# A change to a kernel

A Trainium2 kernel in raw Bass. Each change is traced through the code before it is run; then its result is given, and at the end why.

## The inputs

From the reference program:

~~~python
kernel_name = 'mk_rec_standalone_d1_rec_r8_b88c2e'
~~~

The reference program's inputs, by name, type and shape:

~~~text
r_user: int32 [2048, 1]
r_item: int32 [2048, 3]
r_rec_his: int32 [2048, 200, 3]
L0_rec_table_user: float32 [6250, 64]
L0_rec_table_i1: float32 [1000, 32]
L0_rec_table_i2: float32 [1000, 32]
L0_rec_table_i3: float32 [1000, 32]
L0_rec_w_att1: float32 [36, 384]
L0_rec_b_att1: float32 [36]
L0_rec_w_att2: float32 [1, 36]
L0_rec_b_att2: float32 [1]
L0_rec_w1: float32 [200, 256]
L0_rec_b1: float32 [200]
L0_rec_a1: float32 [200]
L0_rec_g1: float32 [200]
L0_rec_be1: float32 [200]
L0_rec_w2: float32 [80, 200]
L0_rec_b2: float32 [80]
L0_rec_a2: float32 [80]
L0_rec_g2: float32 [80]
L0_rec_be2: float32 [80]
L0_rec_w3: float32 [1, 80]
L0_rec_b3: float32 [1]
~~~

## The kernel

This version passes the check below. Parts that the changes do not touch are left out, as marked.

~~~python
from contextlib import ExitStack
import concourse.bass as bass
from concourse import mybir
F32 = mybir.dt.float32
BF16 = mybir.dt.bfloat16
I32 = mybir.dt.int32
U32 = mybir.dt.uint32
ALU = mybir.AluOpType
ACT = mybir.ActivationFunctionType
AX = mybir.AxisListType
FEAT = (1, 2, 0)
def build(nc, r_user, r_item, r_his, table_user, table_i1, table_i2, table_i3, w_att1, b_att1,
          w_att2, b_att2, w1, b1, a1, g1, be1, w2, b2, a2, g2, be2, w3, b3, out):
    B, HIST, NF = r_his.shape
    V, D = table_i1.shape
    VU, DU = table_user.shape
    HID = w_att1.shape[0]
    H1, H2 = w1.shape[0], w2.shape[0]
    tables = (table_i1, table_i2, table_i3)
    E = NF * D
    EPS = 1e-8
    ROUND = 1.5 * 2.0 ** 23
    POS = HIST // 2
    POSP = 112
    HI, LO = 40, 25
    MID = LO // 2
    FAR = 2.0 ** 100
    HB = 8
    LP = LO + 1
    HJ, U, W = HB + NF * HI, NF * LP, NF * LO
    TILE, HALF = 128, 64
    TILES = B // TILE
    STEPS = 16
    SLOTS = 32
    PER = 16
    RING = 6
    MH = H1 // 2
    ROUNDS = ((0, 4), (4, 8), (8, 12), (12, 16), (16, 19), (19, 22), (22, 25))
    NR = len(ROUNDS)
    assert HI * LO == V and HJ <= 128 and STEPS * 8 == TILE and 2 * POS == HIST
    with ExitStack() as ctx:
        def sb(name, shape, dt=F32):
            return ctx.enter_context(nc.sbuf_tensor(name, shape, dt))
        def pb(name, shape, dt=F32):
            return ctx.enter_context(nc.psum_tensor(name, shape, dt))
        def sem(name):
            return ctx.enter_context(nc.semaphore(name))
# ... lines 48 to 53 left out
        onehot_hi = sb("onehot_hi", [POSP, RING, PER, HJ], BF16)
# ... lines 55 to 75 left out
        identf = sb("identf", [128, 128])
        identb = sb("identb", [128, 128], BF16)
        minus_identb = sb("minus_identb", [128, 128], BF16)
        table_blk = sb("table_blk", [HJ, LO, NF, D])
        tableT = sb("tableT", [E + 1, LO, HJ])
# ... lines 81 to 93 left out
        mapq = sb("mapq", [E + 1, E + 1])
        vcol = sb("vcol", [E, 2])
# ... lines 96 to 98 left out
        w1_rows = weights_flat[0:MH, 0:2 * (2 * E + DU)].rearrange("p (m k) -> p m k", m=2)
        wa = weights_flat[0:HID, 2048:2048 + 4 * E].rearrange("p (a j e) -> p a j e", a=4, j=NF)
        wd = weights_flat[0:HID + 1, 2560:2560 + E + 1]
        w2col = weights_flat[0:HID + 1, 2688:2688 + E + 1]
        w1T = sb("w1T", [E, 3, 2, MH])
        w2_rows = weights_flat[0:H2, 1024:1024 + H1]
        w2T = sb("w2T", [MH, 2, H2])
        w3T = sb("w3T", [H2, 1])
        par1 = sb("par1", [MH, 4, 2])
        par2 = sb("par2", [H2, 4])
        b3s = sb("b3s", [1, 1])
        x1_tile = sb("x1_tile", [MH, 2, TILE])
        x1_rows = nc.dram_tensor("x1_rows", [MH, 2, B], F32).ap()
# ... lines 112 to 115 left out
        x1 = scores_flat[0:MH, 0:4 * B].bitcast(F32).rearrange("p (m b) -> p m b", m=2)
# ... lines 117 to 126 left out
        weights_in = sem("weights_in")
        tables_in = sem("tables_in")
        small_in = sem("small_in")
# ... lines 130 to 134 left out
        blk_zero = sem("blk_zero")
        const_ready = sem("const_ready")
        pool_step = sem("pool_step")
        attw_ready = sem("attw_ready")
        vcol_ready = sem("vcol_ready")
        mapq_ready = sem("mapq_ready")
# ... lines 141 to 148 left out
        rim_zero = sem("rim_zero")
        x1_out = sem("x1_out")
        x1_in = sem("x1_in")
# ... lines 152 to 164 left out
        scoretab_in = [sem(f"scoretab_in{c}") for c in range(5)]
# ... lines 166 to 169 left out
        task_copied = sem("task_copied")
# ... lines 171 to 182 left out
        def hi_first(j):
            return HB + j * HI
        def ring_slot(n):
            return n % 5 if n < STEPS - 1 else RING - 1
        def sums_before(k, n):
            return 2 * k - (8 if 5 <= n < STEPS - 1 else 10 if n < 5 else 2 * STEPS - 2)
        def ring_used(k, n):
            return not isinstance(k, int) or sums_before(k, n) > 0
        prologue = (["attw"] + [("tableT", i) for i in range(7)] + [("digit", 1, 0), ("digit", 0, 0), "item", "query",
                                                                    "w1T", "w1uT", "w2T"])
        DIGITS0 = prologue.index(("digit", 0, 0)) + 1
        ITEM0 = prologue.index("item") + 1
        QUERY0 = prologue.index("query") + 1
        def bank(seq):
            b = sel[:, seq % 4, :] if isinstance(seq, int) and seq < len(prologue) else misc[:, :]
            return b, b.bitcast(BF16)
        def split_bank(first, r):
            banks = [acc[:, :], misc[:, :], wsum_ps[:, 0, :]] + [sel[:, i, :] for i in range(4)]
            n = ROUNDS[r][1] - ROUNDS[r][0]
            return (banks[r] if first else acc[:, :])[:, 0:n * TILE].rearrange("p (b l) -> p b l", l=n)
        FIN = ["finish", "layer1"]
        PARTS = 7
        FIN_SLOT = 9
        EVERY = {0: "item", 1: "query", 2: ("digit", 1, 1), 3: ("digit", 0, 1), FIN_SLOT + PARTS - 1: "finish",
                 FIN_SLOT + PARTS: "layer1", 19: "userT", 20: ("digit", 1, 0), 21: ("digit", 0, 0)}
        IN_FIRST = {s: w for s, w in EVERY.items() if w not in FIN}
        IN_LAST = {s: w for s, w in EVERY.items() if w not in ("item", "query", ("digit", 1, 0), ("digit", 0, 0))}
        def tasks_of(t):
            if isinstance(t, int) and t == 0:
                return IN_FIRST
            return IN_LAST if isinstance(t, int) and t == TILES - 1 else EVERY
        def tasks_start(t):
            if isinstance(t, int) and t == 0:
                return len(prologue)
            return (t - 1) * len(EVERY) + (len(prologue) + len(IN_FIRST))
        def task_before(t, slot):
            return tasks_start(t) + sorted(tasks_of(t)).index(slot)
        LAST_FIN = tasks_start(TILES - 1) + len(IN_LAST)
        ROWS = (0, 16, 32, 64, 96, 128)
        CHUNKS = len(ROWS) - 1
# ... lines 223 to 226 left out
        SPLIT_DONE = 3 * NR
        LAG = 5
        AHEAD = 2
        N_SMALL = 2 * NF + 1 + 3 + 8
        EARLY = 3
        RUN = 7
        assert (TILES - 2) % RUN == 0
        ctx.enter_context(nc.allow_non_contiguous_dma(reason="a few hundred weights and ids, loaded once"))
        block = ctx.enter_context(nc.Block())
        @block.sync
        def _(sp):
            def await_ge(signal, value):
                sp.wait_ge(signal, value)
                if not isinstance(value, int):
                    sp.sem_inc(sp_passed, 1)
            his_rows = r_his.rearrange("b (c l) f -> (b c) (l f)", c=2)
            sp.dma_start(raw[:, :], his_rows[0:2 * HALF, :]).then_inc(raw_in, 16)
            sp.dma_start(item_ids[:, :, :], r_item.rearrange("(t p) f -> p t f", p=TILE)).then_inc(item_ids_in, 16)
            wsrc = w_att1.rearrange("h (a f e) -> h a f e", a=4, f=NF)
            for j in range(NF):
                sp.dma_start(wa[:, :, j, :], wsrc[:, :, FEAT[j], :]).then_inc(weights_in, 16)
            sp.wait_ge(attw_ready, 1)
            sp.dma_start(w2col[0:HID, E:E + 1], w_att2.rearrange("o h -> h o")).then_inc(weights_in, 16)
            sp.dma_start(wd[0:HID, E:E + 1], b_att1.rearrange("(h o) -> h o", o=1)).then_inc(weights_in, 16)
            sp.dma_start(wd[HID:HID + 1, E:E + 1], b_att2.rearrange("(h o) -> h o", o=1)).then_inc(weights_in, 16)
            sp.wait_ge(blk_zero, 1)
            for j in range(NF):
                src = tables[FEAT[j]]
                sp.dma_start(table_blk[hi_first(j):hi_first(j) + HI, :, j, :],
                             src.rearrange("(h l) e -> h l e", l=LO)).then_inc(tables_in, 16)
            sp.wait_ge(far_made, 3)
            for j in range(NF):
                sp.dma_start(far[0:1, j, :], far_rows[:, 0, :]).then_inc(far_in, 16)
                sp.dma_start(far[1 + 2 * j:2 + 2 * j, j, :], far_rows[:, 1, :]).then_inc(far_in, 16)
                sp.dma_start(far[2 + 2 * j:3 + 2 * j, j, :], far_rows[:, 2, :]).then_inc(far_in, 16)
            def load_rows(h):
                await_ge(digits_b_ready, 2 * h)
                sp.dma_start(raw[:, :], his_rows[bass.ds(h * 2 * HALF, 2 * HALF), :]).then_inc(raw_in, 16)
            def turn_hi(t, n):
                k = t * STEPS + n
                await_ge(hi_ready, k + 1)
                await_ge(lo_rows_ready, k + 1)
                if not (isinstance(k, int) and k < 4):
                    await_ge(sel_full, 2 * k - 6)
                sp.dma_start(hiT[:, n % 4, 0:PER * POSP].rearrange("p (g l) -> p g l", g=PER),
                             onehot_hi[:, ring_slot(n), :, :].rearrange("p g h -> p (g h)"), transpose=True
                             ).then_inc(hiT_in[n % 4], 16)
            def place_scores(t, c):
                await_ge(split_copied, SPLIT_DONE * (t + 1))
                b0, b1 = ROWS[c], ROWS[c + 1]
                if isinstance(t, int) and t == 0:
                    sp.wait_ge(scoretab_zero, b0 // HALF + 1)
                else:
                    await_ge(sel_full, SLOTS * t - (SLOTS - b1 // 4))
                hb, rows = b0 // HALF, slice(b0 % HALF, b0 % HALF + b1 - b0)
                for j in range(NF):
                    r = slice(hi_first(j), hi_first(j) + HI)
                    sp.dma_start(scoretab[r, hb, j, rows, :, :].rearrange("p b k v -> p (b k v)"),
                                 scores_b[r, b0:b1, :, :].rearrange("p b k v -> p (b k v)")
                                 ).then_inc(scoretab_in[c], 16)
            def keep_x1(t):
                await_ge(task_copied, task_before(t + 1, FIN_SLOT + PARTS) + 1)
                sp.dma_start(x1_rows[:, :, bass.ds(t * TILE, TILE)], x1_tile[:, :, :]).then_inc(x1_out, 16)
            def tile(t, last=False):
                for n in range(STEPS):
# ... lines 292 to 297 left out
                    if n < 2:
                        place_scores(t, 3 + n)
                    if n in (2, 9) and not last:
                        load_rows(2 * t + 2 + n // 9)
                    if n == 11 and not last and not (isinstance(t, int) and t == 0):
                        keep_x1(t - 1)
                    if n == 11 and last:
                        sp.wait_ge(x1_out, 16 * (TILES - 2))
                        sp.wait_ge(scoretab_in[CHUNKS - 1], TILES * NF * 16)
                        sp.dma_start(x1[:, :, 0:(TILES - 2) * TILE], x1_rows[:, :, 0:(TILES - 2) * TILE]).then_inc(x1_in, 16)
                    if n >= 14 and not last:
                        place_scores(t + 1, n - 13)
            load_rows(1)
            for n in range(AHEAD):
                turn_hi(0, n)
            for c in range(3):
                place_scores(0, c)
            tile(0)
            with sp.Fori(1, TILES - 1) as t:
                tile(t)
            tile(TILES - 1, last=True)
            sp.wait_ge(head_copied, 8)
            sp.dma_start(out.rearrange("(o b) -> o b", o=1), probs).then_inc(out_done, 16)
            sp.wait_ge(out_done, 16)
        @block.gpsimd
        def _(pool):
            n_step = [0]
            def await_ge(signal, value):
                pool.wait_ge(signal, value)
                if not isinstance(value, int):
                    pool.sem_inc(pool_passed, 1)
            def chain(ins):
                n_step[0] += 1
                ins.then_inc(pool_step, 1)
                pool.wait_ge(pool_step, n_step[0])
            def copy_item_ids(t, made):
                pool.tensor_copy(ids_now[:, 0:NF], ids_u[:, bass.ds(t, 1), 0:NF].rearrange("p o f -> p (o f)")
                                 ).then_inc(ids_ready, 1)
                await_ge(ids_ready, made)
            def gather_items(features):
                for j in features:
                    pool.indirect_dma_start(out=item_rows[:, j, :], out_offset=None, in_=tables[FEAT[j]],
                                            in_offset=bass.IndirectOffsetOnAxis(ap=ids_now[:, j:j + 1], axis=0)
                                            ).then_inc(item_rows_in, 16)
            def gather_users(t, made):
                pool.tensor_copy(ids_now[:, NF:NF + 1], ids_u[:, bass.ds(t, 1), NF:NF + 1].rearrange("p o f -> p (o f)")
                                 ).then_inc(ids_ready, 1)
                await_ge(ids_ready, made)
                pool.indirect_dma_start(out=user_rows[:, :], out_offset=None, in_=table_user,
                                        in_offset=bass.IndirectOffsetOnAxis(ap=ids_now[:, NF:NF + 1], axis=0)
                                        ).then_inc(user_rows_in, 16)
            def split(t, n):
                k = t * STEPS + n
                p2 = n % 2
                def twice(ap):
                    return ap.unsqueeze(2).to_broadcast([POS, PER, 2])
# ... lines 354 to 368 left out
                pool.tensor_tensor(parts[:, p2, :, 2, :], twice(score_r[:, :]), parts[:, p2, :, 1, :], ALU.subtract
                                   ).then_inc(parts_ready, 1)
            def step(t, n, last=False):
                split(t, n)
                if n == 1 and not last:
                    await_ge(task_full, task_before(t, 0) + 1)
                    copy_item_ids(t + 2, 2 * t + 3)
                    gather_items((0,))
                if n == 2 and not last:
                    gather_items((1, 2))
                if n == 3:
                    if not (isinstance(t, int) and t == 0):
                        await_ge(task_full, tasks_start(t) - 2)
                    gather_users(t, 2 * t + (3 if last else 4))
# ... lines 383 to 421 left out
        def _(pe):
            def await_ge(signal, value):
                pe.wait_ge(signal, value)
                if not isinstance(value, int):
                    pe.sem_inc(pe_passed, 1)
            def hi_columns(s4, g):
                return onehot_hi[0:POS, s4, g, :]
            def read_scores(t, s):
                k = t * SLOTS + s
                if s % 2 == 0:
                    pe.wait_ge(hiT_in[s // 2 % 4], 16 * (t * (STEPS // 4) + s // 8 + 1))
                if 4 * s in ROWS:
                    pe.wait_ge(scoretab_in[ROWS.index(4 * s)], (t + 1) * (NF * 16))
                if not (isinstance(k, int) and k < 2):
                    pe.wait_ge(score_ready, k - 1)
                for c in range(8):
                    b = (s % 16) * 4 + c // 2
                    o = sel[:, 2 * (s % 2) + c // 4, (c % 4) * W:(c % 4 + 1) * W].rearrange("p (j v) -> p j v", j=NF)
                    g = (s % 2) * 8 + c
                    rows = hiT[0:HJ, s // 2 % 4, g * POSP:g * POSP + 128]
                    for i in range(3):
                        mm = pe.matmul(o, rows, scoretab[0:HJ, s // 16, :, b, i, :],
                                       start=(i == 0), stop=(i == 2))
                mm.then_inc(sel_full, 1)
# ... lines 446 to 475 left out
            def task(what, seq, t, part=0, parts_n=1):
                def share(items):
                    return items[part * len(items) // parts_n:(part + 1) * len(items) // parts_n]
# ... lines 479 to 486 left out
                if name == "attw":
                    await_ge(attw_ready, 3)
                    pe.matmul(misc[0:E, 0:1], wa[:, 0, :, :].rearrange("p j e -> p (j e)"), w2col[0:HID, E:E + 1],
                              start=True, stop=True)
# ... lines 491 to 499 left out
                elif name == "w1T":
                    await_ge(small_in, 16 * N_SMALL)
                    for m in range(2):
                        for g in range(2):
# ... lines 504 to 524 left out
                elif name == "query":
                    if isinstance(t, int) and t == 0:
                        await_ge(mapq_ready, 1)
                    mm = pe.matmul(misc[0:E + 1, 0:TILE], mapq[:, :], item_now[:, :], start=True, stop=True)
                elif name == "finish":
# ... lines 530 to 546 left out
                        mm = pe.matmul(o, w1T[0:DU, 2, m, :], userT[:, :], start=False, stop=True)
                if part == parts_n - 1:
                    mm.then_inc(task_full, 1)
            def slot(t, s, last=False):
                read_scores(t, s)
                here = tasks_of(t)
                if FIN_SLOT <= s < FIN_SLOT + PARTS:
                    end = FIN_SLOT + PARTS - 1
                    if end in here:
                        task("finish", task_before(t, end), t - 1, s - FIN_SLOT, PARTS)
                elif s in here:
                    what = here[s]
                    of = t
                    if what in ("item", "query", ("digit", 1, 0), ("digit", 0, 0)):
                        of = t + 1
                    elif what == "layer1":
                        of = t - 1
                    task(what, task_before(t, s), of)
                if s >= LAG:
                    add_scores(t, s - LAG)
                elif not (isinstance(t, int) and t == 0):
                    add_scores(t - 1, s - LAG + SLOTS)
                if s in split_at and not last:
                    r, piece = split_at[s]
                    if r == 0 and piece == "first":
                        await_ge(task_copied, task_before(t, 1) + 1)
                    split_piece(r, piece, SPLIT_DONE * (t + 1) + (3 * r + (piece if piece in (1, 2) else 0)))
            pe.wait_ge(const_ready, 1)
            for seq, what in enumerate(prologue):
                task(what, seq, 0)
            for stage in range(3):
                for r in range(NR):
                    if stage == 0 and r == 0:
                        await_ge(task_copied, QUERY0)
                    if stage == 0 and r == 3:
                        await_ge(task_copied, len(prologue))
                    if stage == 1 and r == 0:
                        pe.wait_ge(const_ready, 2)
                    split_piece(r, stage if stage else "all", NR * (stage - 1) + r + 1 if stage else 0, first=True)
            pe.wait_ge(split_copied, 3 * NR)
# ... lines 587 to 605 left out
                pe.wait_ge(y_ready, 8 + q + 1)
                pe.wait_ge(head_copied, 4)
                pe.matmul(sel[0:1, q, :], w3T[:, :], norm2[:, q * 512:(q + 1) * 512],
                          start=True, stop=True).then_inc(head_full, 1)
        @block.scalar
        def _(act):
            act.dma_start(user_ids[:, :], r_user.rearrange("(t p) o -> p (t o)", p=TILE)).then_inc(user_ids_in, 16)
            n_small = 0
            for g in range(2):
                for j in range(NF):
                    act.dma_start(w1_rows[:, :, g * E + j * D:g * E + (j + 1) * D],
                                  w1.rearrange("(m p) k -> p m k", m=2)[:, :, g * E + FEAT[j] * D:g * E + (FEAT[j] + 1) * D]
                                  ).then_inc(small_in, 16)
                    n_small += 1
            act.dma_start(w1_rows[:, :, 2 * E:2 * E + DU], w1.rearrange("(m p) k -> p m k", m=2)[:, :, 2 * E:2 * E + DU]
                          ).then_inc(small_in, 16)
            act.dma_start(w2_rows, w2).then_inc(small_in, 16)
            act.dma_start(w3T[:, :], w3.rearrange("o h -> h o")).then_inc(small_in, 16)
            act.dma_start(b3s[:, :], b3.rearrange("(o h) -> o h", o=1)).then_inc(small_in, 16)
            n_small += 4
            for i, v in enumerate((b1, a1, g1, be1)):
                act.dma_start(par1[:, i, :], v.rearrange("(m p) -> p m", m=2)).then_inc(small_in, 16)
                n_small += 1
            for i, v in enumerate((b2, a2, g2, be2)):
                act.dma_start(par2[:, i:i + 1], v.rearrange("(p o) -> p o", o=1)).then_inc(small_in, 16)
                n_small += 1
            assert n_small == N_SMALL
            def copy_sums(t, s):
                act.wait_ge(wsum_full, t * SLOTS + s + 1)
                k = t * 4 + s // 8
                if s % 8 == 0 and not (isinstance(k, int) and k < 2):
                    act.wait_ge(weightsum_in, NF * 16 * (k - 1))
                act.activation(wsum_ring[:, (s // 8) % 2, :, 4 * (s % 8):4 * (s % 8) + 4]
                               .rearrange("p u b -> p b u"),
                               wsum_ps[:, s % 2, 0:4 * W].rearrange("p (b u) -> p b u", b=4), ACT.Copy
                               ).then_inc(wsum_copied, 1)
            def split_copy(r, stage, full, first=False):
                act.wait_ge(split_full, full)
                act.activation(scores_b[:, :, stage, slice(*ROUNDS[r])], split_bank(first, r), ACT.Copy
                               ).then_inc(split_copied, 1)
            def task(what, seq, t):
                misc, misc_b = bank(seq)
                act.wait_ge(task_full, seq + 1)
                name = what if isinstance(what, str) else what[0]
                if name == "attw":
                    act.activation(vcol[:, :], misc[0:E, 0:2], ACT.Copy).then_inc(vcol_ready, 1)
                    act.activation(mapq[0:E, E:E + 1], misc[0:E, 0:1], ACT.Copy)
                    ins = act.activation(mapq[E:E + 1, :], misc[E:E + 1, 2:E + 3], ACT.Copy)
                elif name == "tableT":
                    i = what[1]
                    w = min(4, LO - 4 * i)
                    ins = act.activation(tableT[0:E, 4 * i:4 * i + w, :].rearrange("p l h -> p (l h)"),
                                         misc[0:E, 0:w * HJ], ACT.Copy)
                elif name == "w1T":
                    ins = act.activation(w1T[:, 0:2, :, :].rearrange("p g m h -> p (g m h)"), misc[0:E, 0:4 * MH], ACT.Copy)
                elif name == "w1uT":
                    ins = act.activation(w1T[0:DU, 2, :, :].rearrange("p m h -> p (m h)"), misc[0:DU, 0:2 * MH], ACT.Copy)
                elif name == "w2T":
                    ins = act.activation(w2T[:, :, :].rearrange("p m h -> p (m h)"), misc[0:MH, 0:2 * H2], ACT.Copy)
                elif name == "digit":
                    kind, hb = what[1], what[2]
                    if not (isinstance(t, int) and t == 0):
                        if kind == 1:
                            act.wait_ge(hi_ready, (t - 1) * STEPS + 8 * hb + 8)
                        else:
                            act.wait_ge(lo_ready, (t - 1) * STEPS + 8 * hb + 8)
                    src = misc_b[0:POS, 0:2 * NF * HALF]
                    ins = act.activation(digits[:, hb, kind, :, :, :].rearrange("p g j d -> p j g d"),
                                         src.rearrange("p (j g) -> p j g", j=NF).unsqueeze(3)
                                         .to_broadcast([POS, NF, 2 * HALF, 2]), ACT.Copy)
                elif name == "item":
                    if not (isinstance(t, int) and t <= 1):
                        act.activation(item_prev[:, :], item_last[:, :], ACT.Copy).then_inc(item_kept, 1)
                        act.wait_ge(item_kept, 2 * t - 2)
                    if not (isinstance(t, int) and t == 0):
                        act.activation(item_last[:, :], item_now[0:E, :], ACT.Copy).then_inc(item_kept, 1)
                        act.wait_ge(item_kept, 2 * t - 1)
                    ins = act.activation(item_now[0:E, :], misc[0:E, 0:TILE], ACT.Copy)
                elif name == "query":
                    ins = act.activation(queryT[:, :], misc[0:E + 1, 0:TILE], ACT.Copy)
                elif name == "finish":
                    ins = act.activation(browseT[:, :], misc[0:E, 0:TILE], ACT.Copy)
                elif name == "userT":
                    ins = act.activation(userT[:, :], misc[0:DU, 0:TILE], ACT.Copy)
                elif name == "layer1":
                    direct = isinstance(t, int) and t >= TILES - 2
                    if direct:
                        act.wait_ge(scoretab_in[CHUNKS - 1], TILES * NF * 16)
                    for m in range(2):
                        o = x1[:, m, t * TILE:(t + 1) * TILE] if direct else x1_tile[:, m, :]
                        ins = act.activation(o, misc[0:MH, m * TILE:(m + 1) * TILE], ACT.Identity, bias=par1[:, 0, m:m + 1])
                ins.then_inc(task_copied, 1)
            def collect_sums(t, w, j):
                k = 4 * t + w
                if j == 0:
                    act.wait_ge(wsum_copied, 8 * k + 8)
                    if not (isinstance(k, int) and k < 1):
                        act.wait_ge(weightsum_in, NF * 16 * k)
                    if w == 0 and not (isinstance(t, int) and t == 0):
                        act.wait_ge(task_full, task_before(t, FIN_SLOT + PARTS - 1) + 1)
                r = slice(hi_first(j) if j else 0, hi_first(j) + HI)
                act.dma_start(weightsum[r, w, :, :].rearrange("p l b -> p (l b)"),
                              wsum_ring[r, w % 2, j * LO:(j + 1) * LO, :].rearrange("p l b -> p (l b)")
                              ).then_inc(weightsum_in, 16)
            def scale_raw(h):
                act.wait_ge(raw_in, 16 * (h + 1))
                act.activation(raw_f[:, :], raw[:, :], ACT.Identity, bias=offset[:, :], scale=1.0 / LO
                               ).then_inc(raw_f_ready, 1)
            def lo_rows(t, n):
                k = t * STEPS + n
                hb, g0 = n // 8, (n % 8) * PER
                if n in (0, 8):
                    if isinstance(t, int) and t == 0 and n == 0:
                        act.wait_ge(task_copied, DIGITS0)
                    elif n == 0:
                        act.wait_ge(task_copied, tasks_start(t))
                    else:
                        act.wait_ge(task_copied, task_before(t, 3) + 1)
                if ring_used(k, n):
                    act.wait_ge(wsum_full, sums_before(k, n))
                low = digits[:, hb, 0, g0:g0 + PER, :, 0]
                rows = onehot_hi[0:POS, ring_slot(n), :, 1:1 + 2 * NF].rearrange("p g (j i) -> p g j i", i=2)
                act.activation(rows[:, :, :, 0], low, ACT.Identity, bias=centre[:, :])
                act.activation(rows[:, :, :, 1], low, ACT.Square, bias=centre[:, :]).then_inc(lo_rows_ready, 1)
            def slot(t, s, last=False):
                here = tasks_of(t)
                if s in here:
                    what = here[s]
                    of = t
                    if what in ("item", "query", ("digit", 1, 0), ("digit", 0, 0)):
                        of = t + 1
                    elif what in FIN:
                        of = t - 1
                    task(what, task_before(t, s), of)
                if s >= LAG:
                    copy_sums(t, s - LAG)
                elif not (isinstance(t, int) and t == 0):
                    copy_sums(t - 1, s - LAG + SLOTS)
                ahead = s // 2 + AHEAD
                if s % 2 == 0 and ahead < STEPS:
                    lo_rows(t, ahead)
                elif s % 2 == 0 and not last:
                    lo_rows(t + 1, ahead - STEPS)
                if s in (4, 5, 6) and not (isinstance(t, int) and t == 0):
                    collect_sums(t - 1, 3, s - 4)
                for w, first in enumerate((16, 20, 28)):
                    if first <= s < first + NF:
                        collect_sums(t, w, s - first)
                if s in (8, 23) and not last:
                    scale_raw(2 * t + 2 + s // 23)
                if s == SLOTS - 2 and not last and not (isinstance(t, int) and t == 0):
                    act.wait_ge(x1_out, 16 * t)
                if s in split_at and split_at[s][1] != "first" and not last:
                    r, piece = split_at[s]
                    stage = piece if piece in (1, 2) else 0
                    if r == 0 and stage == 0:
                        for c in range(CHUNKS):
                            act.wait_ge(scoretab_in[c], (t + 1) * (NF * 16))
                    split_copy(r, stage, SPLIT_DONE * (t + 1) + (3 * r + stage + 1))
            act.wait_ge(bias_ready, 2)
            scale_raw(0)
            act.wait_ge(blk_zero, 2)
            for seq, what in enumerate(prologue[:QUERY0]):
                task(what, seq, 0)
            act.wait_ge(small_in, 16 * N_SMALL)
            for seq in range(QUERY0, len(prologue)):
                task(prologue[seq], seq, 0)
            for n in range(AHEAD):
                lo_rows(0, n)
            scale_raw(1)
            for stage in range(3):
                for r in range(NR):
                    split_copy(r, stage, NR * stage + r + 1, first=True)
# ... lines 779 to 801 left out
            for q in range(4):
                act.wait_ge(head_full, q + 1)
                act.activation(x2[:, q * 512:(q + 1) * 512], sel[0:H2, q, :], ACT.Identity,
                               bias=par2[:, 0:1]).then_inc(head_copied, 1)
            act.wait_ge(dve_tail, 3)
            act.activation(dice[0:H2, 2:3, 1], dice[0:H2, 2:3, 0], ACT.Sqrt).then_inc(root_ready, 1)
# ... lines 808 to 813 left out
            for q in range(4):
                act.wait_ge(head_full, 4 + q + 1)
                act.activation(probs[:, q * 512:(q + 1) * 512], sel[0:1, q, :], ACT.Sigmoid,
                               bias=b3s[:, :]).then_inc(head_copied, 1)
        @block.vector
        def _(dve):
            def onehot_high(t, n):
                k = t * STEPS + n
                hb, g0 = n // 8, (n % 8) * PER
                if n == 0:
                    dve.wait_ge(task_copied, DIGITS0 - 1 if isinstance(t, int) and t == 0 else tasks_start(t) - 1)
                elif n == 8:
                    dve.wait_ge(task_copied, task_before(t, 2) + 1)
                if ring_used(k, n):
                    dve.wait_ge(wsum_full, sums_before(k, n))
                dve.tensor_tensor(onehot_hi[0:POS, ring_slot(n), :, HB:].rearrange("p g (j v d) -> p g j v d", j=NF, d=2),
                                  digits[:, hb, 1, g0:g0 + PER, :, :].unsqueeze(3)
                                  .to_broadcast([POS, PER, NF, HI // 2, 2]),
                                  iota_hi[:, :].rearrange("p (v d) -> p v d", d=2).unsqueeze(1).unsqueeze(1)
                                  .to_broadcast([POS, PER, NF, HI // 2, 2]),
                                  ALU.is_equal).then_inc(hi_ready, 1)
            def onehot_low(t, n):
# ... lines 836 to 839 left out
                elif n == 8:
                    dve.wait_ge(task_copied, task_before(t, 3) + 1)
                if not (isinstance(k, int) and k < 2):
                    dve.wait_ge(scaled_ready, k - 1)
# ... lines 844 to 849 left out
            def pick(t, s):
                k = t * SLOTS + s
                n = s // 2
                g0 = (s % 2) * 8
                dve.wait_ge(sel_full, k + 1)
                dve.tensor_reduce(score_j[:, n % 2, g0:g0 + 8, :].rearrange("p (q c) j -> p q (c j)", q=2),
                                  sel[0:POS, 2 * (s % 2):2 * (s % 2) + 2, 0:4 * W].rearrange("p q (c v) -> p q c v", v=LO),
                                  AX.X, ALU.max).then_inc(score_ready, 1)
            def scale(t, n):
                k = t * STEPS + n
                dve.wait_ge(lo_ready, k + 1)
                dve.wait_ge(parts_ready, k + 1)
                if not (isinstance(k, int) and k < 2):
                    dve.wait_ge(wsum_full, 2 * k - 2)
                ins = dve.tensor_tensor(
                    scaled_lo[:, n % 2, :, :, :].rearrange("p q i (u d) -> p (q i) u d", d=2),
                    onehot_lo[:, n % 2, :, :, :].rearrange("p q j v -> p q (j v)").unsqueeze(2)
                    .to_broadcast([POS, PER, 3, U]).rearrange("p q i (u d) -> p q i u d", d=2),
                    parts[:, n % 2, :, :, :].rearrange("p q i d -> p (q i) d").unsqueeze(2)
                    .to_broadcast([POS, 3 * PER, U // 2, 2]), ALU.mult)
                ins.then_inc(scaled_ready, 1)
            def make_digits(h, op, taken):
                if op == 0:
                    dve.wait_ge(raw_f_ready, h + 1)
                    dve.tensor_scalar(digit_hi[:, :], raw_f[:, :], ROUND, ROUND - 1.0, ALU.add, ALU.subtract
                                      ).then_inc(digit_hi_ready, 1)
                elif op == 1:
                    if not (isinstance(taken, int) and taken == 0):
                        dve.wait_ge(task_full, taken)
                    dve.wait_ge(digit_hi_ready, h + 1)
                    first = raw[:, :].rearrange("p (l f) -> p l f", f=NF)[:, :, 0:1].to_broadcast([2 * HALF, POS, NF])
                    dve.scalar_tensor_tensor(digits_b[:, 1, :].rearrange("p (l f) -> p l f", f=NF), first, 1.0,
                                             digit_hi[:, :].rearrange("p (l f) -> p l f", f=NF), ALU.min, ALU.mult
                                             ).then_inc(digits_b_ready, 1)
                else:
                    dve.scalar_tensor_tensor(digits_b[:, 0, :], digit_hi[:, :], -float(LO), raw[:, :], ALU.mult, ALU.add
                                             ).then_inc(digits_b_ready, 1)
            def step(t, n, last=False):
                pick(t, 2 * n)
                if n + AHEAD < STEPS:
                    onehot_high(t, n + AHEAD)
                elif not last:
                    onehot_high(t + 1, n + AHEAD - STEPS)
                onehot_low(t, n)
                pick(t, 2 * n + 1)
                if 5 <= n <= 7 and not last:
                    make_digits(2 * t + 2, n - 5, task_before(t, 3) + 1)
                if 12 <= n <= 14 and not last:
                    make_digits(2 * t + 3, n - 12, task_before(t, 21) + 1)
                if n > 0:
                    scale(t, n - 1)
                elif not (isinstance(t, int) and t == 0):
                    scale(t - 1, STEPS - 1)
            dve.memset(centre[:, :], float(LO - MID)).then_inc(bias_ready, 1)
            dve.memset(offset[:, :], -float(MID) / LO).then_inc(bias_ready, 1)
            dve.memset(w2col[:, :], 0.0).then_inc(dve_tail_pre, 1)
            dve.memset(wd[:, :], 0.0).then_inc(dve_tail_pre, 1)
            dve.wait_ge(dve_tail_pre, 2)
            dve.memset(w2col[:, E:E + 1], 1.0).then_inc(attw_ready, 1)
            dve.memset(table_blk[:, :, :, :], 0.0).then_inc(blk_zero, 1)
            dve.memset(far[:, :, :], 0.0).then_inc(far_zero, 1)
            dve.wait_ge(far_zero, 1)
            dve.memset(far_rows[:, 2, :], -FAR).then_inc(far_made, 1)
            dve.memset(tableT[E:E + 1, :, :], 0.0).then_inc(dve_tail_pre, 1)
            dve.memset(item_now[E:E + 1, :], 1.0)
            dve.wait_ge(dve_tail_pre, 3)
            dve.memset(tableT[E:E + 1, :, hi_first(NF - 1):HJ], 1.0).then_inc(blk_zero, 1)
            dve.wait_ge(weights_in, (NF + 3) * 16)
            flat = [wa[:, a, :, :].rearrange("p j e -> p (j e)") for a in range(4)]
            dve.tensor_tensor(wd[0:HID, 0:E], flat[1], flat[2], ALU.subtract).then_inc(attw_ready, 1)
            dve.tensor_tensor(flat[0], flat[0], flat[2], ALU.add).then_inc(attw_ready, 1)
            for op in range(3):
                make_digits(0, op, 0)
            dve.memset(onehot_hi[96:POSP, :, :, :], 0.0).then_inc(rim_zero, 1)
            dve.memset(hiT[:, :, PER * POSP:], 0.0).then_inc(dve_tail_pre, 1)
            dve.wait_ge(rim_zero, 1)
            dve.memset(onehot_hi[0:POS, :, :, 0:1], 1.0)
            dve.memset(onehot_hi[0:POS, :, :, HB - 1:HB], 0.0).then_inc(dve_tail_pre, 1)
            dve.wait_ge(vcol_ready, 1)
            dve.wait_ge(const_ready, 2)
            dve.tensor_scalar(mapq[0:E, 0:E], identf[0:E, 0:E], vcol[:, 1:2], None, ALU.mult).then_inc(mapq_ready, 1)
            for hb in range(2):
                dve.memset(scoretab_flat[:, hb * W * 3 * HALF:(hb + 1) * W * 3 * HALF].bitcast(F32), 0.0
                           ).then_inc(scoretab_clear, 1)
            dve.wait_ge(far_in, 3 * NF * 16)
            dve.wait_ge(scoretab_clear, 2)
            for hb in range(2):
                for j in range(NF):
                    ins = dve.tensor_copy(scoretab[0:HB, hb, j, :, 0, :],
                                          far[:, j, :].unsqueeze(1).to_broadcast([HB, HALF, LO]))
                ins.then_inc(scoretab_zero, 1)
            dve.wait_ge(const_ready, 3)
            for n in range(AHEAD):
                onehot_high(0, n)
            for op in range(3):
                make_digits(1, op, DIGITS0)
            for n in range(STEPS):
                step(0, n)
            with dve.Fori(1, TILES - 1) as t:
                for n in range(STEPS):
                    step(t, n)
            for n in range(STEPS):
                step(TILES - 1, n, last=True)
            scale(TILES - 1, STEPS - 1)
            dve.wait_ge(x1_in, 16)
            for m in range(2):
                for q in range(EARLY):
                    dve.bn_stats(stats[0:MH, m, q, :], x1[:, m, q * 512:(q + 1) * 512])
            tail_n = [5]
            def chain(ins):
                tail_n[0] += 1
                ins.then_inc(dve_tail_pre, 1)
                dve.wait_ge(dve_tail_pre, tail_n[0])
            def moments(x, rows, m0, m1, q0):
                for m in range(m0, m1):
                    for q in range(q0, 4):
                        ins = dve.bn_stats(stats[0:rows, m, q, :], x(m)[:, q * 512:(q + 1) * 512])
                chain(ins)
                for m in range(m0, m1):
                    ins = dve.bn_aggr(mv[0:rows, m, :], stats[0:rows, m, :, :].rearrange("p q s -> p (q s)"))
                chain(ins)
                dve.tensor_scalar(dice[0:rows, m0:m1, 0], mv[0:rows, m0:m1, 1], float(B) / (B - 1), EPS,
                                  ALU.mult, ALU.add).then_inc(dve_tail, 1)
            def affine(rows, m0, m1, gamma, beta, alpha):
                d = dice[0:rows, m0:m1, :]
                dve.tensor_scalar(d[:, :, 5], alpha, -1.0, 1.0, ALU.mult, ALU.add)
                chain(dve.reciprocal(d[:, :, 2], d[:, :, 1]))
                chain(dve.tensor_tensor(d[:, :, 3], d[:, :, 2], gamma, ALU.mult))
                chain(dve.tensor_tensor(d[:, :, 6], mv[0:rows, m0:m1, 0], d[:, :, 3], ALU.mult))
                dve.tensor_tensor(d[:, :, 4], beta, d[:, :, 6], ALU.subtract).then_inc(dve_tail, 1)
            dve.wait_ge(task_copied, LAST_FIN + len(FIN))
            moments(lambda m: x1[:, m, :], MH, 0, 2, EARLY)
            dve.wait_ge(root_ready, 1)
            affine(MH, 0, 2, par1[:, 2, :], par1[:, 3, :], par1[:, 1, :])
            for q in range(4):
                for m in range(2):
                    c = slice(q * 512, (q + 1) * 512)
                    dve.wait_ge(gate_ready, 2 * q + m + 1)
                    chain(dve.tensor_scalar(gate1[:, m, c], gate1[:, m, c], dice[0:MH, m, 5:6], par1[:, 1, m:m + 1],
                                            ALU.mult, ALU.add))
                    dve.tensor_tensor(norm1[:, m, c], norm1[:, m, c], gate1[:, m, c], ALU.mult).then_inc(y_ready, 1)
            dve.wait_ge(head_copied, 4)
            moments(lambda m: x2, H2, 2, 3, 0)
            dve.wait_ge(root_ready, 2)
            affine(H2, 2, 3, par2[:, 2:3], par2[:, 3:4], par2[:, 1:2])
            for q in range(4):
                c = slice(q * 512, (q + 1) * 512)
                dve.wait_ge(gate_ready, 8 + q + 1)
                chain(dve.tensor_scalar(gate2[:, c], gate2[:, c], dice[0:H2, 2, 5:6], par2[:, 1:2], ALU.mult, ALU.add))
                dve.tensor_tensor(norm2[:, c], norm2[:, c], gate2[:, c], ALU.mult).then_inc(y_ready, 1)
_INS = ['r_user', 'r_item', 'r_rec_his', 'L0_rec_table_user', 'L0_rec_table_i1', 'L0_rec_table_i2',
        'L0_rec_table_i3', 'L0_rec_w_att1', 'L0_rec_b_att1', 'L0_rec_w_att2', 'L0_rec_b_att2', 'L0_rec_w1',
        'L0_rec_b1', 'L0_rec_a1', 'L0_rec_g1', 'L0_rec_be1', 'L0_rec_w2', 'L0_rec_b2', 'L0_rec_a2',
        'L0_rec_g2', 'L0_rec_be2', 'L0_rec_w3', 'L0_rec_b3']
def kernel(**inputs):
# ... lines 1005 to 1009 left out
    for name in _INS:
        a = np.ascontiguousarray(inputs[name])
        arrays[f"in_{name}_dram"] = a
        args.append(nc.dram_tensor(f"in_{name}_dram", a.shape, mybir.dt.from_np(a.dtype), kind="ExternalInput").ap())
    rows = inputs["r_user"].shape[0]
    out = nc.dram_tensor("out_0_dram", (rows,), F32, kind="ExternalOutput").ap()
# ... lines 1016 to 1019 left out
~~~

## The check

Each version is built for the chip and then run in the instruction-level simulator with its race detector on. The run must end, and the outputs must be finite and agree with the reference within bounds. A version can fail by a data race, a semaphore race, a deadlock, NaN or inf, wrong values, a read of memory that it has not written, or a refusal by the build. The simulator fills memory that was never written with NaN and refuses most reads of bytes that still belong to an earlier tile. The race detector takes semaphore waits and drains, with what follows from them, as order. Queue order serves between TensorE's matmuls and transposes, except in the row-tile case below; on another engine it does not order a compute instruction's write after an earlier compute instruction's read, whatever the distance. It also counts as data races, when nothing orders them, two engines on one PSUM bank and 32-partition quadrant, reads included; two matmuls from different row tiles of one tiling mode into one bank and quadrant; and two Pool instructions in which different Q7 cores both read or both write the same 16 partitions, the cores being counted from each operand's start partition. A wait on an engine's compute instruction covers its earlier compute instructions. Most reads of SBUF or PSUM bytes last written under another tensor's name are refused, padding included.

## Change 1, to the kernel above

~~~diff
--- before.py
+++ after.py
@@ -188,8 +188,7 @@
             return 2 * k - (8 if 5 <= n < STEPS - 1 else 10 if n < 5 else 2 * STEPS - 2)
         def ring_used(k, n):
             return not isinstance(k, int) or sums_before(k, n) > 0
-        prologue = (["attw"] + [("tableT", i) for i in range(7)] + [("digit", 1, 0), ("digit", 0, 0), "item", "query",
-                                                                    "w1T", "w1uT", "w2T"])
+        prologue = ["attw"] + [("tableT", i) for i in range(7)] + ["item", "query", ("digit", 1, 0), ("digit", 0, 0)]
         DIGITS0 = prologue.index(("digit", 0, 0)) + 1
         ITEM0 = prologue.index("item") + 1
         QUERY0 = prologue.index("query") + 1
@@ -206,6 +205,7 @@
         EVERY = {0: "item", 1: "query", 2: ("digit", 1, 1), 3: ("digit", 0, 1), FIN_SLOT + PARTS - 1: "finish",
                  FIN_SLOT + PARTS: "layer1", 19: "userT", 20: ("digit", 1, 0), 21: ("digit", 0, 0)}
         IN_FIRST = {s: w for s, w in EVERY.items() if w not in FIN}
+        IN_FIRST.update({5: "w1T", 6: "w1uT", 8: "w2T"})
         IN_LAST = {s: w for s, w in EVERY.items() if w not in ("item", "query", ("digit", 1, 0), ("digit", 0, 0))}
         def tasks_of(t):
             if isinstance(t, int) and t == 0:
@@ -230,6 +230,7 @@
         N_SMALL = 2 * NF + 1 + 3 + 8
         EARLY = 3
         RUN = 7
+        RELOADS = tuple(range(4, 4 + (TILES - 2) // 2))
         assert (TILES - 2) % RUN == 0
         ctx.enter_context(nc.allow_non_contiguous_dma(reason="a few hundred weights and ids, loaded once"))
         block = ctx.enter_context(nc.Block())
@@ -242,13 +243,6 @@
             his_rows = r_his.rearrange("b (c l) f -> (b c) (l f)", c=2)
             sp.dma_start(raw[:, :], his_rows[0:2 * HALF, :]).then_inc(raw_in, 16)
             sp.dma_start(item_ids[:, :, :], r_item.rearrange("(t p) f -> p t f", p=TILE)).then_inc(item_ids_in, 16)
-            wsrc = w_att1.rearrange("h (a f e) -> h a f e", a=4, f=NF)
-            for j in range(NF):
-                sp.dma_start(wa[:, :, j, :], wsrc[:, :, FEAT[j], :]).then_inc(weights_in, 16)
-            sp.wait_ge(attw_ready, 1)
-            sp.dma_start(w2col[0:HID, E:E + 1], w_att2.rearrange("o h -> h o")).then_inc(weights_in, 16)
-            sp.dma_start(wd[0:HID, E:E + 1], b_att1.rearrange("(h o) -> h o", o=1)).then_inc(weights_in, 16)
-            sp.dma_start(wd[HID:HID + 1, E:E + 1], b_att2.rearrange("(h o) -> h o", o=1)).then_inc(weights_in, 16)
             sp.wait_ge(blk_zero, 1)
             for j in range(NF):
                 src = tables[FEAT[j]]
@@ -301,13 +295,36 @@
                         load_rows(2 * t + 2 + n // 9)
                     if n == 11 and not last and not (isinstance(t, int) and t == 0):
                         keep_x1(t - 1)
-                    if n == 11 and last:
-                        sp.wait_ge(x1_out, 16 * (TILES - 2))
-                        sp.wait_ge(scoretab_in[CHUNKS - 1], TILES * NF * 16)
-                        sp.dma_start(x1[:, :, 0:(TILES - 2) * TILE], x1_rows[:, :, 0:(TILES - 2) * TILE]).then_inc(x1_in, 16)
+                    if n in RELOADS and last:
+                        i = RELOADS.index(n)
+                        if i == 0:
+                            sp.wait_ge(x1_out, 16 * (TILES - 2))
+                            sp.wait_ge(scoretab_in[CHUNKS - 1], TILES * NF * 16)
+                        cols = slice(i * 2 * TILE, (i + 1) * 2 * TILE)
+                        sp.dma_start(x1[:, :, cols], x1_rows[:, :, cols]).then_inc(x1_in, 16)
                     if n >= 14 and not last:
                         place_scores(t + 1, n - 13)
             load_rows(1)
+            n_small = 0
+            for g in range(2):
+                for j in range(NF):
+                    sp.dma_start(w1_rows[:, :, g * E + j * D:g * E + (j + 1) * D],
+                                  w1.rearrange("(m p) k -> p m k", m=2)[:, :, g * E + FEAT[j] * D:g * E + (FEAT[j] + 1) * D]
+                                  ).then_inc(small_in, 16)
+                    n_small += 1
+            sp.dma_start(w1_rows[:, :, 2 * E:2 * E + DU], w1.rearrange("(m p) k -> p m k", m=2)[:, :, 2 * E:2 * E + DU]
+                          ).then_inc(small_in, 16)
+            sp.dma_start(w2_rows, w2).then_inc(small_in, 16)
+            sp.dma_start(w3T[:, :], w3.rearrange("o h -> h o")).then_inc(small_in, 16)
+            sp.dma_start(b3s[:, :], b3.rearrange("(o h) -> o h", o=1)).then_inc(small_in, 16)
+            n_small += 4
+            for i, v in enumerate((b1, a1, g1, be1)):
+                sp.dma_start(par1[:, i, :], v.rearrange("(m p) -> p m", m=2)).then_inc(small_in, 16)
+                n_small += 1
+            for i, v in enumerate((b2, a2, g2, be2)):
+                sp.dma_start(par2[:, i:i + 1], v.rearrange("(p o) -> p o", o=1)).then_inc(small_in, 16)
+                n_small += 1
+            assert n_small == N_SMALL
             for n in range(AHEAD):
                 turn_hi(0, n)
             for c in range(3):
@@ -550,10 +567,9 @@
             def slot(t, s, last=False):
                 read_scores(t, s)
                 here = tasks_of(t)
-                if FIN_SLOT <= s < FIN_SLOT + PARTS:
-                    end = FIN_SLOT + PARTS - 1
-                    if end in here:
-                        task("finish", task_before(t, end), t - 1, s - FIN_SLOT, PARTS)
+                end = FIN_SLOT + PARTS - 1
+                if FIN_SLOT <= s <= end and end in here:
+                    task("finish", task_before(t, end), t - 1, s - FIN_SLOT, PARTS)
                 elif s in here:
                     what = here[s]
                     of = t
@@ -609,27 +625,14 @@
                           start=True, stop=True).then_inc(head_full, 1)
         @block.scalar
         def _(act):
+            wsrc = w_att1.rearrange("h (a f e) -> h a f e", a=4, f=NF)
+            for j in range(NF):
+                act.dma_start(wa[:, :, j, :], wsrc[:, :, FEAT[j], :]).then_inc(weights_in, 16)
+            act.wait_ge(attw_ready, 1)
+            act.dma_start(w2col[0:HID, E:E + 1], w_att2.rearrange("o h -> h o")).then_inc(weights_in, 16)
+            act.dma_start(wd[0:HID, E:E + 1], b_att1.rearrange("(h o) -> h o", o=1)).then_inc(weights_in, 16)
+            act.dma_start(wd[HID:HID + 1, E:E + 1], b_att2.rearrange("(h o) -> h o", o=1)).then_inc(weights_in, 16)
             act.dma_start(user_ids[:, :], r_user.rearrange("(t p) o -> p (t o)", p=TILE)).then_inc(user_ids_in, 16)
-            n_small = 0
-            for g in range(2):
-                for j in range(NF):
-                    act.dma_start(w1_rows[:, :, g * E + j * D:g * E + (j + 1) * D],
-                                  w1.rearrange("(m p) k -> p m k", m=2)[:, :, g * E + FEAT[j] * D:g * E + (FEAT[j] + 1) * D]
-                                  ).then_inc(small_in, 16)
-                    n_small += 1
-            act.dma_start(w1_rows[:, :, 2 * E:2 * E + DU], w1.rearrange("(m p) k -> p m k", m=2)[:, :, 2 * E:2 * E + DU]
-                          ).then_inc(small_in, 16)
-            act.dma_start(w2_rows, w2).then_inc(small_in, 16)
-            act.dma_start(w3T[:, :], w3.rearrange("o h -> h o")).then_inc(small_in, 16)
-            act.dma_start(b3s[:, :], b3.rearrange("(o h) -> o h", o=1)).then_inc(small_in, 16)
-            n_small += 4
-            for i, v in enumerate((b1, a1, g1, be1)):
-                act.dma_start(par1[:, i, :], v.rearrange("(m p) -> p m", m=2)).then_inc(small_in, 16)
-                n_small += 1
-            for i, v in enumerate((b2, a2, g2, be2)):
-                act.dma_start(par2[:, i:i + 1], v.rearrange("(p o) -> p o", o=1)).then_inc(small_in, 16)
-                n_small += 1
-            assert n_small == N_SMALL
             def copy_sums(t, s):
                 act.wait_ge(wsum_full, t * SLOTS + s + 1)
                 k = t * 4 + s // 8
@@ -765,11 +768,9 @@
             act.wait_ge(bias_ready, 2)
             scale_raw(0)
             act.wait_ge(blk_zero, 2)
-            for seq, what in enumerate(prologue[:QUERY0]):
+            for seq, what in enumerate(prologue):
                 task(what, seq, 0)
-            act.wait_ge(small_in, 16 * N_SMALL)
-            for seq in range(QUERY0, len(prologue)):
-                task(prologue[seq], seq, 0)
+            act.wait_ge(rim_zero, 1)
             for n in range(AHEAD):
                 lo_rows(0, n)
             scale_raw(1)
@@ -902,11 +903,11 @@
                     scale(t - 1, STEPS - 1)
             dve.memset(centre[:, :], float(LO - MID)).then_inc(bias_ready, 1)
             dve.memset(offset[:, :], -float(MID) / LO).then_inc(bias_ready, 1)
+            dve.memset(table_blk[:, :, :, :], 0.0).then_inc(blk_zero, 1)
             dve.memset(w2col[:, :], 0.0).then_inc(dve_tail_pre, 1)
             dve.memset(wd[:, :], 0.0).then_inc(dve_tail_pre, 1)
             dve.wait_ge(dve_tail_pre, 2)
             dve.memset(w2col[:, E:E + 1], 1.0).then_inc(attw_ready, 1)
-            dve.memset(table_blk[:, :, :, :], 0.0).then_inc(blk_zero, 1)
             dve.memset(far[:, :, :], 0.0).then_inc(far_zero, 1)
             dve.wait_ge(far_zero, 1)
             dve.memset(far_rows[:, 2, :], -FAR).then_inc(far_made, 1)
@@ -920,14 +921,17 @@
             dve.tensor_tensor(flat[0], flat[0], flat[2], ALU.add).then_inc(attw_ready, 1)
             for op in range(3):
                 make_digits(0, op, 0)
+            dve.wait_ge(vcol_ready, 1)
+            dve.wait_ge(const_ready, 2)
+            dve.tensor_scalar(mapq[0:E, 0:E], identf[0:E, 0:E], vcol[:, 1:2], None, ALU.mult).then_inc(mapq_ready, 1)
             dve.memset(onehot_hi[96:POSP, :, :, :], 0.0).then_inc(rim_zero, 1)
             dve.memset(hiT[:, :, PER * POSP:], 0.0).then_inc(dve_tail_pre, 1)
             dve.wait_ge(rim_zero, 1)
             dve.memset(onehot_hi[0:POS, :, :, 0:1], 1.0)
             dve.memset(onehot_hi[0:POS, :, :, HB - 1:HB], 0.0).then_inc(dve_tail_pre, 1)
-            dve.wait_ge(vcol_ready, 1)
-            dve.wait_ge(const_ready, 2)
-            dve.tensor_scalar(mapq[0:E, 0:E], identf[0:E, 0:E], vcol[:, 1:2], None, ALU.mult).then_inc(mapq_ready, 1)
+            dve.wait_ge(const_ready, 3)
+            for n in range(AHEAD):
+                onehot_high(0, n)
             for hb in range(2):
                 dve.memset(scoretab_flat[:, hb * W * 3 * HALF:(hb + 1) * W * 3 * HALF].bitcast(F32), 0.0
                            ).then_inc(scoretab_clear, 1)
@@ -938,9 +942,6 @@
                     ins = dve.tensor_copy(scoretab[0:HB, hb, j, :, 0, :],
                                           far[:, j, :].unsqueeze(1).to_broadcast([HB, HALF, LO]))
                 ins.then_inc(scoretab_zero, 1)
-            dve.wait_ge(const_ready, 3)
-            for n in range(AHEAD):
-                onehot_high(0, n)
             for op in range(3):
                 make_digits(1, op, DIGITS0)
             for n in range(STEPS):
@@ -951,7 +952,7 @@
             for n in range(STEPS):
                 step(TILES - 1, n, last=True)
             scale(TILES - 1, STEPS - 1)
-            dve.wait_ge(x1_in, 16)
+            dve.wait_ge(x1_in, 16 * len(RELOADS))
             for m in range(2):
                 for q in range(EARLY):
                     dve.bn_stats(stats[0:MH, m, q, :], x1[:, m, q * 512:(q + 1) * 512])
~~~

### Trace

1. Hunks, in order.
 - `prologue`: item and query now precede the digits; w1T, w1uT and w2T leave it.
 - `IN_FIRST` gains slots 5, 6, 8 (bank `misc`).
 - `RELOADS` is new.
 - SP loses the `wa`, `w2col`, `wd` loads and the `attw_ready` wait.
 - The `x1` reload becomes several DMAs from n=4 (`x1_in`).
 - SP gains the small loads (`small_in`).
 - PE `slot` tests `end in here` first.
 - ACT gains the attention weight loads, loses the small loads and the `small_in` wait, and gains a `rim_zero` wait.
 - DVE moves the `table_blk` memset, `mapq` and the first `onehot_high` earlier, and waits for `16 * len(RELOADS)`.

2. Task counts. Before, the prologue had 15 and `IN_FIRST` 7, so 22; now 12 and 10, so 22. `tasks_start(t)` for t>=1 is unchanged. New indices are item 8, query 9, digit(1,0) 10, digit(0,0) 11, so ITEM0=9, QUERY0=10, DIGITS0=12. `onehot_high(0,0)` waits `DIGITS0 - 1` = 11, which is the copy of digit(1,0). `lo_rows` waits 12. `make_digits(1, op, DIGITS0)` waits for `task_full` 12. In the first tile slots 19, 20, 21 remain last, so `tasks_start(t) - 1` still names digit(1,0). All agree.

3. Do the split rounds start too soon? Round 0 waits `QUERY0` = 10, which covers tableT and query. Round 3 first uses a `sel` bank and waits `len(prologue)` = 12, all copies. ACT runs its split copies after the whole prologue. This closes.

4. Weights in tile 0. PE w1T holds `await_ge(small_in, 16 * N_SMALL)`, and SP issues all those loads after `load_rows(1)`. ACT dropped its own wait, yet it copies w1T only after `act.wait_ge(task_full, seq + 1)`, an increment that follows PE's wait. `par1`, `par2` and `b3s` are read later, so they are ordered transitively. Seq is 16, 17, 18, hence `misc`. The guard before a task writes the bank, and the storage behind `weights_flat`, are in left-out lines. A cycle is not seen: ACT copies slot 5 before `copy_sums(0,0)`, and PE slot 6 needs only that copy.

5. PE `slot`: slots 5, 6, 8 lie below `FIN_SLOT`, so in tile 0 they take the `elif`; in later tiles slots 9 to 15 take the finish branch as before. No change in effect.

6. Attention weights. DVE sets `w2col[:, E:E+1]` to 1.0 after `dve_tail_pre` 2 and then raises `attw_ready`. ACT waits 1 before its three column loads, and that covers both zero memsets. DVE waits `(NF + 3) * 16` for `weights_in`; ACT issues NF + 3 loads. `table_blk` is cleared before `blk_zero` 1, which SP waits. Closed.

7. `onehot_hi` rim. Does ACT's `lo_rows` write columns 1 to 6 of partitions 96 to POS while the memset of `onehot_hi[96:POSP]` runs? Formerly `mapq_ready` followed that memset, so the query copy ordered it. Now `mapq` is earlier, and the added `act.wait_ge(rim_zero, 1)` orders it instead. Columns 0 and 7 are disjoint from ACT's. `hiT` padding is cleared before the first `hi_ready`, which SP and then PE inherit. `iota_hi` has `const_ready` 3 before `onehot_high`. Closed.

8. Reload arithmetic. For `TILES` = 16 (B = 2048, matching four 512-wide pieces in the tail), RELOADS is 4 to 10, seven DMAs of 256 columns, 1792 = 14 * 128. SP has waited `x1_out` 224, the 14 kept tiles. `x1_in` reaches 112, and DVE waits 112. Count and coverage are right.

9. What bytes does the reload overwrite? `x1 = scores_flat[0:MH, 0:4 * B].bitcast(F32)`; the guard on `scoretab_in` shows that `scores_b` shares this storage. Can a `place_scores` DMA of the last tile still be reading it? The chunks are rows 0, 16, 32, 64, 96. Chunk 3 (rows 64 to 96) is issued at n=0 of the last tile and chunk 4 at n=1. The reload waits `scoretab_in[CHUNKS - 1]` only, that is chunk 4. Chunk 3 has its own semaphore, `scoretab_in[3]`.

10. How was chunk 3 ordered at n=11? PE waits `scoretab_in[ROWS.index(4 * s)]` at slots 0, 4, 8, 16, 24, so chunk 3 at slot 16. Through `turn_hi(t, 13)`, SP knew `sel_full` 32t + 20, which includes slot 16. The direct layer1 copy on ACT is likewise at slot 16, after PE's `task_full`. So chunks 0 to 3 were implied and only chunk 4 needed an explicit wait.

11. The same test at n=4. Taking AHEAD = 2 as the hand-off, `turn_hi(t, 6)` waits `sel_full` 32t + 6 and `hi_ready` 16t + 7. The latter comes from DVE step 4, after `pick(t, 8)`, so PE slot 8 is known. That closes chunks 0, 1 and 2. Slot 16 becomes known only at n=8, through `pick(t, 16)`. `lo_rows_ready` on ACT reaches slot 8 at most. So at n=4 to 7 nothing on SP follows `scoretab_in[3]` at its last value.

12. Do the bytes meet? `scores_b` is contiguous as (b k v) with 3 * 25 = 75 bf16 per row. If it starts at the base of `scores_flat`, rows 64 to 96 are bf16 4800 to 7200, fp32 words 2400 to 3600. In `x1`, m=1 begins at word 2048, so those words are columns 352 to 1552. The reloads at n=5, 6, 7 write columns 256 to 1024 of both m, and partitions from 8 up to MH overlap chunk 3's source. The write meets an unfinished read.

13. Could chunk 4's completion stand for chunk 3's? Both are on SP's queue. The Trainium skill's DMA page says completion is not FIFO per issuing engine and that the completion semaphore is the ordering an author has. It also says that the increment lands after earlier writes of the same SDMA engine, so equal 40-partition copies may be safe in practice. The check counts waits, and no wait names chunk 3. ACT's split code waits on every chunk separately.

14. Weighing: the prologue moves close. The riskiest new access is the early reload of `x1` over `scores_b` while chunk 3 has no wait behind it. The forecast is a data race in the last tile, with some doubt over how same-queue DMAs are treated and over left-out lines.

Verdict before the run: it fails with a data race (chance of passing: 33 in 100).

### Result

The version passed the check.

## Why change 1 passed

A near version failed with a data race:

~~~text
RaceCondition: Single-core race (core 0)
WRITE(onehot_hi) without proper synchronization with prior op WRITE(onehot_hi) which is DVE instruction #18, but this WRITE is only synchronized with DVE instructions through #17.
Prior Instruction I-20298 : DVE Memset out=[dt.uint32@onehot_hi_set+589824:[[6144, 16], [1, 6144]]] mode=Const constant=0  update:S[rim_zero]++1
Current Instruction I-19296 : ACT Activation wait:S[task_copied]>=12 out=[dt.bfloat16@onehot_hi_set+1:[[12288, 100], [128, 16], [2, 3]]] in=[dt.bfloat16@digits_set:[[3072, 100], [2, 48]], dt.float32@centre_set:[[1, 100], [1, 1]], 1, 0] func=ActivationFunctionType.Identity 
~~~

From that version to this one:

~~~diff
--- before.py
+++ after.py
@@ -771,4 +771,5 @@
             for seq, what in enumerate(prologue):
                 task(what, seq, 0)
+            act.wait_ge(rim_zero, 1)
             for n in range(AHEAD):
                 lo_rows(0, n)
~~~

The easiest thing to break was the order between two writes of `onehot_hi`. DVE clears `onehot_hi[96:POSP, :, :, :]`, and ACT's `lo_rows` writes rows `0:POS`. The message gives 100 partitions, so partitions 96 to 99 meet.

In the earlier kernel, `mapq_ready` was raised after the clear. PE's query task waited for it, and ACT reached `lo_rows` only after copying that task.

This change moves the `mapq` instruction ahead of the clear. Counting DVE's printed instructions from `dve.memset(centre` makes `mapq` #17 and the clear #18. The message reports exactly that: the ACT write "is only synchronized with DVE instructions through #17", and the prior write is #18, which updates `rim_zero`. The added `act.wait_ge(rim_zero, 1)` names #18. The deciding rule, from the message and the check, is that another engine's write needs a wait reaching that instruction.

The early reload of `x1` also passed. Its wait on `scoretab_in[CHUNKS - 1]` likely covers chunk 3. Both are SP copies over 40 partitions, which by the DMA page means k = 10 on the same lowest-numbered engines, with each increment landing after that engine's earlier writes. No run isolates this.

On a chip. No chip run of this version is shown, and a pass in the simulator leaves that open.

The trace in hindsight. Step 13 went wrong. It states the increment rule, says the copies "may be safe in practice", then decides that "no wait names chunk 3". It assumed that the checker needs a wait on chunk 3's own semaphore.

The printed code gives the shapes. Every chunk copies `hi_first(j)` to `hi_first(j) + HI`, with `HI` = 40, from one queue, and chunk 4 is issued after chunk 3. On the skill page's rules, k is 10 for both, on the same engines. Chunk 4's full count therefore follows chunk 3's writes, and so its reads. The general warning that completion is not FIFO concerns copies with different k. The check also says that a wait on an engine's compute instruction covers its earlier compute instructions; that it extends to these two copies on one DMA queue is likely, not shown by the message.

Step 12's overlap rests on `scores_b` starting at the base of `scores_flat`, which it only supposes. Step 14 ranked this above the rim. Step 7 had correctly found and closed the rim hazard that the near version's run shows.

To carry over. When an instruction whose semaphore carries order to another engine moves ahead of a memset, check which wait now reaches that memset. Before calling same-queue HWDGE copies unordered, work out k and the engines of each: with equal sets, the later copy's full count follows the earlier copy's writes.
